# Raw-Bass fused four-layer kernel: stencil, per-sample LoRA and category matmul folded into one matrix, block-decomposed masked attention pooling

A Trainium2 kernel in raw Bass, reviewed for correctness before it was run.

## The reference

~~~python
import numpy as np
import jax
import jax.numpy as jnp
def _softmax(x, axis=-1):
    return jax.nn.softmax(x, axis=axis)
def _gelu(x):
    return jax.nn.gelu(x, approximate=True)
def _silu(x):
    return jax.nn.silu(x)
def _sigmoid(x):
    return jax.nn.sigmoid(x)
def _layernorm(x, axis=-1, eps=1e-05):
    m = jnp.mean(x, axis=axis, keepdims=True)
    v = jnp.var(x, axis=axis, keepdims=True)
    return (x - m) / jnp.sqrt(v + eps)
def _scatter_add(tgt, idx, src, axis=0):
    return tgt.at[idx].add(src)
def _segment_sum(src, seg, n):
    return jax.ops.segment_sum(src, seg, n)
kernel_name = 'mk_cond_resid_d4_seqx_r2_3679d4'
def setup_inputs(seed: int=0):
    np.random.seed(seed)
    _w = jnp.asarray
    def _rec_inputs():
        import jax
        import jax.numpy as jnp
        _rk = jax.random.key(seed)
        x = 0.5 + 0.2887 * jax.random.normal(jax.random.fold_in(_rk, 1), (2, 2048, 512), jnp.float32)
        _lenS = 2048 - jax.random.randint(jax.random.fold_in(_rk, 7), (2,), 0, max(1, 2048 // 4) + 1, jnp.int32)
        _lenS2 = 2048 - jax.random.randint(jax.random.fold_in(_rk, 8), (2,), 0, max(1, 2048 // 4) + 1, jnp.int32)
        condB_zX = jax.random.uniform(jax.random.fold_in(_rk, 11), (2,), jnp.float32, 0.0, 0.983423)
        condB_zY = jax.random.uniform(jax.random.fold_in(_rk, 12), (2,), jnp.float32, 0.0, 0.979075)
        condB_zR = jax.random.uniform(jax.random.fold_in(_rk, 13), (2,), jnp.float32, 0.0, 0.9968)
        itok_B_0_3 = jax.random.randint(jax.random.fold_in(_rk, 14), (2,), 0, 4, jnp.int32)
        itok_B_0_30 = jax.random.randint(jax.random.fold_in(_rk, 15), (2,), 0, 31, jnp.int32)
        itok_B_0_2 = jax.random.randint(jax.random.fold_in(_rk, 16), (2,), 0, 3, jnp.int32)
        return (x, condB_zX, condB_zY, condB_zR, itok_B_0_3, itok_B_0_30, itok_B_0_2)
    x, condB_zX, condB_zY, condB_zR, itok_B_0_3, itok_B_0_30, itok_B_0_2 = _rec_inputs()
    def _L0_cond_setup():
        import jax, jax.numpy as jnp
        import numpy as np
        key = jax.random.key(seed)
        k1, k2, k3, k4 = jax.random.split(key, 4)
        B, H, W = (64, 512, 512)
        return {'y': jax.random.uniform(k1, (B, H, W), dtype=jnp.float32), 'zX': jax.random.uniform(k2, (B, 1), dtype=jnp.float32), 'zY': jax.random.uniform(k3, (B, 1), dtype=jnp.float32), 'zR': jax.random.uniform(k4, (B, 1), dtype=jnp.float32), 'dx': 1, 'dy': 1}
    _L0_cond_all = _L0_cond_setup()
    _L0_cond_in = {k: v for k, v in _L0_cond_all.items() if k in ()}
    del _L0_cond_all
    def _L1_cond_setup():
        import jax, jax.numpy as jnp
        import numpy as np
        D = 512
        RANK = 16
        ALPHA = 16.0
        SCALING = ALPHA / RANK
        N_LANG = 4
        B, S = (32, 1024)
        key = jax.random.key(seed)
        k1, k2, k3, k4, k5 = jax.random.split(key, 5)
        x = jax.random.normal(k1, (B, S, D), dtype=jnp.float32)
        language_ids = jax.random.randint(k2, (B,), 0, N_LANG, dtype=jnp.int32)
        lora_A = jax.random.normal(k3, (N_LANG, RANK, D), dtype=jnp.float32) * 0.02
        lora_B = jax.random.normal(k4, (N_LANG, D, RANK), dtype=jnp.float32) * 0.02
        lang_embed = jax.random.normal(k5, (N_LANG, D), dtype=jnp.float32) * 0.02
        return {'x': x, 'language_ids': language_ids, 'lora_A': lora_A, 'lora_B': lora_B, 'lang_embed': lang_embed}
    _L1_cond_all = _L1_cond_setup()
    _L1_cond_in = {k: v for k, v in _L1_cond_all.items() if k in ('lora_A', 'lora_B', 'lang_embed')}
    del _L1_cond_all
    def _L2_cond_setup():
        import jax, jax.numpy as jnp
        import numpy as np
        C, I, O = (32, 512, 512)
        B, T = (64, 256)
        key = jax.random.key(seed)
        kx, kc, kw, kb = jax.random.split(key, 4)
        x = jax.random.normal(kx, (B, T, I), dtype=jnp.float32)
        cat_ids = jax.random.randint(kc, (B,), 0, C)
        W = 0.02 * jax.random.normal(kw, (C, I, O), dtype=jnp.float32)
        b = jnp.zeros((C, O), dtype=jnp.float32)
        return {'x': x, 'cat_ids': cat_ids, 'W': W, 'b': b}
    _L2_cond_all = _L2_cond_setup()
    _L2_cond_in = {k: v for k, v in _L2_cond_all.items() if k in ('W', 'b')}
    del _L2_cond_all
    def _L3_cond_setup():
        import jax, jax.numpy as jnp
        import numpy as np
        NEG_INF = -1e+30
        key = jax.random.key(seed)
        k1, k2, k3, k4, k5 = jax.random.split(key, 5)
        B, S, D, A = (16, 512, 512, 128)
        hidden = jax.random.normal(k1, (B, S, D), dtype=jnp.float32)
        W1 = jax.random.normal(k2, (D, A), dtype=jnp.float32) / np.sqrt(D)
        b1 = jax.random.normal(k3, (A,), dtype=jnp.float32) * 0.01
        v = jax.random.normal(k4, (A,), dtype=jnp.float32) / np.sqrt(A)
        prompt_type_ids = jax.random.randint(k5, (B,), 0, 3, dtype=jnp.int32)
        return {'hidden': hidden, 'W1': W1, 'b1': b1, 'v': v, 'prompt_type_ids': prompt_type_ids}
    _L3_cond_all = _L3_cond_setup()
    _L3_cond_in = {k: v for k, v in _L3_cond_all.items() if k in ('W1', 'b1', 'v')}
    del _L3_cond_all
    return {'x': x, 'condB_zX': condB_zX, 'condB_zY': condB_zY, 'condB_zR': condB_zR, 'itok_B_0_3': itok_B_0_3, 'itok_B_0_30': itok_B_0_30, 'itok_B_0_2': itok_B_0_2, 'L1_cond_lora_A': _L1_cond_in['lora_A'], 'L1_cond_lora_B': _L1_cond_in['lora_B'], 'L1_cond_lang_embed': _L1_cond_in['lang_embed'], 'L2_cond_W': _L2_cond_in['W'], 'L2_cond_b': _L2_cond_in['b'], 'L3_cond_W1': _L3_cond_in['W1'], 'L3_cond_b1': _L3_cond_in['b1'], 'L3_cond_v': _L3_cond_in['v']}
def reference(x, condB_zX, condB_zY, condB_zR, itok_B_0_3, itok_B_0_30, itok_B_0_2, L1_cond_lora_A, L1_cond_lora_B, L1_cond_lang_embed, L2_cond_W, L2_cond_b, L3_cond_W1, L3_cond_b1, L3_cond_v):
    import jax
    import jax.numpy as jnp
    def _L0_cond_ref(y, zX, zY, zR, dx, dy):
        import jax, jax.numpy as jnp
        import numpy as np
        yp_x = jnp.pad(y, ((0, 0), (0, 0), (1, 1)), mode='reflect')
        lap_x = (yp_x[:, :, :-2] - 2.0 * y + yp_x[:, :, 2:]) / (dx * dx)
        yp_y = jnp.pad(y, ((0, 0), (1, 1), (0, 0)), mode='reflect')
        lap_y = (yp_y[:, :-2, :] - 2.0 * y + yp_y[:, 2:, :]) / (dy * dy)
        du_dt = zX[:, :, None] * lap_x + zY[:, :, None] * lap_y + zR[:, :, None] * y * (1.0 - y)
        return du_dt
    def _L1_cond_ref(x, language_ids, lora_A, lora_B, lang_embed):
        import jax, jax.numpy as jnp
        import numpy as np
        D = 512
        RANK = 16
        ALPHA = 16.0
        SCALING = ALPHA / RANK
        N_LANG = 4
        B, S = (32, 1024)
        A = lora_A[language_ids]
        Bm = lora_B[language_ids]
        emb = lang_embed[language_ids]
        t = jnp.einsum('bsd,brd->bsr', x, A)
        lora_out = jnp.einsum('bsr,bdr->bsd', t, Bm) * SCALING
        return lora_out + emb[:, None, :]
    def _L2_cond_ref(x, cat_ids, W, b):
        import jax, jax.numpy as jnp
        import numpy as np
        C, I, O = (32, 512, 512)
        B, T = (64, 256)
        selected_W = W[cat_ids]
        selected_b = b[cat_ids]
        if x.ndim == 2:
            return jnp.einsum('bi,bio->bo', x, selected_W) + selected_b
        return jnp.einsum('bti,bio->bto', x, selected_W) + selected_b[:, None, :]
    def _L3_cond_ref(hidden, W1, b1, v, prompt_type_ids):
        import jax, jax.numpy as jnp
        import numpy as np
        NEG_INF = -1e+30
        B, S, D = hidden.shape
        attn_in = jnp.tanh(jnp.einsum('bsd,da->bsa', hidden, W1) + b1)
        scores = jnp.einsum('bsa,a->bs', attn_in, v)
        idx = jnp.arange(S)
        j = idx[:, None]
        l = idx[None, :]
        prefix_m = l <= j
        postfix_m = l >= j
        cloze_m = l != j
        pt = prompt_type_ids[:, None, None]
        mask = jnp.where(pt == 0, prefix_m[None], jnp.where(pt == 1, postfix_m[None], cloze_m[None]))
        masked_scores = jnp.where(mask, scores[:, None, :], NEG_INF)
        p = jax.nn.softmax(masked_scores, axis=-1)
        cnt = jnp.sum(mask, axis=-1).astype(hidden.dtype)
        pooled = jnp.einsum('bjl,bld->bjd', p, hidden) / cnt[..., None]
        return pooled
    x = x + _L0_cond_ref(x, condB_zX[:, None], condB_zY[:, None], condB_zR[:, None], 1, 1)
    x = x + _L1_cond_ref(x, itok_B_0_3, L1_cond_lora_A, L1_cond_lora_B, L1_cond_lang_embed)
    x = x + _L2_cond_ref(x, itok_B_0_30, L2_cond_W, L2_cond_b)
    x = x + _L3_cond_ref(x, L3_cond_W1, L3_cond_b1, L3_cond_v, itok_B_0_2)
    return x
_drawn_inputs = setup_inputs
def setup_inputs(seed=0):
    import zlib
    import numpy as np
    out = dict(_drawn_inputs(seed))
    spreads = {'L2_cond_b': (0.0, 0.1)}
    factors = {}
    for name, (base, spread) in spreads.items():
        noise = np.random.default_rng([zlib.crc32(name.encode()), seed]).standard_normal(out[name].shape)
        drawn = base * np.exp(spread * noise) if base else spread * noise
        out[name] = jnp.asarray(drawn.astype(out[name].dtype))
    for name, factor in factors.items():
        out[name] = (out[name] * factor).astype(out[name].dtype)
    return out
~~~

## The kernel

A first version; none has passed the check yet.

The kernel runs all four conditional residual layers in one program with hand-written semaphores. Layers 1 and 2 are folded per sample into one matrix G = (I + AᵀBᵀ)(I + W) plus a bias row, and G·W1 gives the attention projection straight from the stencil output. The pooling layer computes exact softmax weights only inside each 128-row diagonal block and represents every other block by its exp-weighted sum, scaled by exp(block max − row max). Large products run in float32r with hi/lo splitting, and a second SBUF arena reuses the first phase's space.

~~~python
from contextlib import ExitStack
import numpy as np
import concourse.bass as bass
from concourse import mybir
F32 = mybir.dt.float32
F32R = mybir.dt.float32r
I32 = mybir.dt.int32
ALU = mybir.AluOpType
ACT = mybir.ActivationFunctionType
AX_X = mybir.AxisListType.X
P = 128
NEG = -1.0e30
def fused_layers(nc, x, z_x, z_y, z_r, lang_ids, cat_ids, prompt_ids, lora_a, lora_b, lang_embed,
                 cat_w, cat_b, w1, b1, v, out):
    BATCH, S, D = x.shape
    RANK = lora_a.shape[1]
    ATT = w1.shape[1]
    KC = D // P
    T = 4
    ROWS = P * T
    GROUPS = S // ROWS
    NG = BATCH * GROUPS
    NBLK = S // P
    NHALF = T // 2
    H2 = D // 2
    W2 = D - H2 + 2
    assert (KC, NBLK, RANK, ATT) == (4, 16, 16, P) and T == KC
    with ExitStack() as ctx:
        def sb(name, shape, dt=F32):
            return ctx.enter_context(nc.sbuf_tensor(name, shape, dt))
        def sem(name):
            return ctx.enter_context(nc.semaphore(name))
        x3 = sb("x3", [P, BATCH * NBLK, D])
        ident = sb("ident", [P, P])
        below = sb("below", [P, P])
        above = sb("above", [P, P])
        ones = sb("ones", [P, P])
        rep = sb("rep", [NBLK, P])
        sel_f = sb("sel_f", [P, P])
        sel_c = sb("sel_c", [P, P], F32R)
        row_no = sb("row_no", [P, NBLK], I32)
        row_nof = sb("row_nof", [P, NBLK])
        zs = sb("zs", [P, 3, BATCH])
        coef = sb("coef", [P, 3, BATCH])
        pid_i = sb("pid_i", [P, BATCH], I32)
        pidf = sb("pidf", [P, BATCH])
        kind = sb("kind", [P, 3, BATCH])
        pen = sb("pen", [P, 3, BATCH])
        cab = sb("cab", [P, 2, BATCH])
        count = sb("count", [P, BATCH, NBLK])
        mask = sb("mask", [P, BATCH, P])
        bm = sb("bm", [NBLK, BATCH, NBLK])
        bmt = sb("bmt", [NBLK, BATCH, NBLK])
        idx = sb("idx", [1, 2 * BATCH], I32)
        vec_rows = sb("vec_rows", [BATCH * KC + 2, P])
        vec = sb("vec", [P, BATCH * KC + 2])
        sc = sb("sc", [P, BATCH, NBLK])
        arena = (nc.sbuf_base + 63) // 64 * 64
        at = [arena]
        def sb_at(name, shape, dt=F32):
            t = nc.alloc_sbuf_tensor_at(name, shape, dt, offset=at[0])
            at[0] += (int(np.prod(shape[1:])) * 4 + 63) // 64 * 64
            return t
        y = [sb_at(f"y{i}", [P, T + 2, D + 2]) for i in range(2)]
        quad = [sb_at(f"quad{i}", [P, NHALF, D]) for i in range(2)]
        lap = sb_at("lap", [P, NHALF, D])
        x1 = [sb_at(f"x1_{i}", [P, NHALF, D]) for i in range(2)]
        xt_hi = [sb_at(f"xt_hi{i}", [P, KC, ROWS], F32R) for i in range(2)]
        xt_lo = [sb_at(f"xt_lo{i}", [P, KC, ROWS], F32R) for i in range(2)]
        g_hi = [sb_at(f"g_hi{b}", [P, KC, D], F32R) for b in range(BATCH)]
        g_lo = [sb_at(f"g_lo{b}", [P, KC, D], F32R) for b in range(BATCH)]
        gw_hi = [sb_at(f"gw_hi{b}", [P, KC, ATT], F32R) for b in range(BATCH)]
        gw_lo = [sb_at(f"gw_lo{b}", [P, KC, ATT], F32R) for b in range(BATCH)]
        w1_sb = sb_at("w1_sb", [P, KC, ATT])
        cbias = [sb_at(f"cbias{b}", [P, D]) for b in range(BATCH)]
        a_st = sb_at("a_st", [P, D], F32R)
        b_st = sb_at("b_st", [P, D], F32R)
        ct = sb_at("ct", [P, KC])
        pbias = sb_at("pbias", [P, BATCH])
        h_t = [sb_at(f"h_t{i}", [P, ROWS]) for i in range(2)]
        end1 = at[0]
        wg = x3[:, 24:24 + KC, :]
        gt = x3[:, 28:28 + KC, :]
        l1w = [x3[:, 22 + b, :].rearrange("p (c m) -> p c m", c=KC) for b in range(BATCH)]
        a_raw = [x3[:, 20 + b, :] for b in range(BATCH)]
        b_bc = [x3[:, 18 + b, :] for b in range(BATCH)]
        b_raw = [x3[:, 17, b * KC * RANK:(b + 1) * KC * RANK].rearrange("p (c r) -> p c r", c=KC)
                 for b in range(BATCH)]
        at[0] = arena
        xh = sb_at("xh", [P, NBLK, D + 2], F32R)
        xl = sb_at("xl", [P, NBLK, D + 2], F32R)
        pf = sb_at("pf", [P, NBLK, P])
        ph = sb_at("ph", [P, NBLK, P], F32R)
        pl = sb_at("pl", [P, NBLK, P], F32R)
        uf = sb_at("uf", [P, NBLK, P])
        us = sb_at("us", [P, NBLK, P], F32R)
        ew = sb_at("ew", [P, NBLK * P], F32R)
        cs = sb_at("cs", [P, D + 2], F32R)
        ot = [sb_at(f"ot{i}", [P, D]) for i in range(4)]
        selq = sb_at("selq", [NBLK, NBLK, P], F32R)
        s16 = sb_at("s16", [NBLK, P])
        pmx = sb_at("pmx", [NBLK, P + 1])
        sfx = sb_at("sfx", [NBLK, P + 1])
        mrow = sb_at("mrow", [NBLK, P])
        nmh = sb_at("nmh", [NBLK, P], F32R)
        nml = sb_at("nml", [NBLK, P], F32R)
        diagb = sb_at("diagb", [NBLK, NBLK])
        xb16 = sb_at("xb16", [NBLK, NBLK])
        tmp16 = sb_at("tmp16", [NBLK, NBLK])
        be = sb_at("be", [NBLK, 1])
        esub = sb_at("esub", [P, NBLK])
        e_f = sb_at("e_f", [P, NBLK])
        e_hi = sb_at("e_hi", [P, NBLK], F32R)
        e_lo = sb_at("e_lo", [P, NBLK], F32R)
        bmb = sb_at("bmb", [P, NBLK])
        zc = sb_at("zc", [P, NBLK])
        rz = sb_at("rz", [P, NBLK])
        assert max(at[0], end1) <= nc.sbuf_usable_end, (at[0], end1)
        out_ps = [ctx.enter_context(nc.psum_tensor(f"out_ps{i}", [P, 2, 512], F32)) for i in range(2)]
        sum_ps = ctx.enter_context(nc.psum_tensor("sum_ps", [P, 2, 512], F32))
        sc_ps = ctx.enter_context(nc.psum_tensor("sc_ps", [P, 512], F32))
        misc = ctx.enter_context(nc.psum_tensor("misc", [P, 512], F32))
        main_ps = [out_ps[0][:, 0, :], out_ps[0][:, 1, :], out_ps[1][:, 0, :]]
        pre_ps = out_ps[1][:, 1, :]
        tr_ps = [sum_ps[:, 0, :], sum_ps[:, 1, :]]
        nm_ps = [sc_ps, misc]
        idx_loaded = sem("idx_loaded")
        small_loaded = sem("small_loaded")
        w_loaded = [sem(f"w_loaded{b}") for b in range(BATCH)]
        y_loaded = [sem(f"y_loaded{i}") for i in range(2)]
        out_stored = [sem(f"out_stored{i}") for i in range(4)]
        pool_step = sem("pool_step")
        consts_made = sem("consts_made")
        zeroed = sem("zeroed")
        pads_made = sem("pads_made")
        dve_step = sem("dve_step")
        coef_made = sem("coef_made")
        vec_made = sem("vec_made")
        l0_step = sem("l0_step")
        lhs_built = sem("lhs_built")
        quad_made = sem("quad_made")
        transposed = sem("transposed")
        hi_made = sem("hi_made")
        lo_made = sem("lo_made")
        pre_made = sem("pre_made")
        tanh_made = sem("tanh_made")
        main_made = sem("main_made")
        x3_made = sem("x3_made")
        score_made = sem("score_made")
        piece_made = sem("piece_made")
        piece_hi = sem("piece_hi")
        piece_read = sem("piece_read")
        soft_pe = sem("soft_pe")
        soft_dve = sem("soft_dve")
        e_made = sem("e_made")
        ew_made = sem("ew_made")
        nm_made = sem("nm_made")
        arg_made = sem("arg_made")
        exp_made = sem("exp_made")
        wts_made = sem("wts_made")
        xh_made = sem("xh_made")
        xl_made = sem("xl_made")
        sums_made = sem("sums_made")
        cs_hi = sem("cs_hi")
        cs_made = sem("cs_made")
        pooled = sem("pooled")
        out_made = sem("out_made")
        N_SMALL = 7 + BATCH
        N_WLOAD = 7
        def y_loads(n):
            g = n % GROUPS
            return (3 if g == 0 else 1) + (3 if g == GROUPS - 1 else 1) + 1
        def y_count(n):
            return 16 * sum(y_loads(m) for m in range(n % 2, n + 1, 2))
        block = ctx.enter_context(nc.Block())
        @block.sync
        def _(sp):
            def load_group(n):
                b, g = divmod(n, GROUPS)
                r0 = g * ROWS
                t, s = y[n % 2], y_loaded[n % 2]
                if n >= 2:
                    sp.wait_ge(l0_step, 10 * (n - 1))
                sp.dma_start(t[:, 1:T + 1, 1:D + 1],
                             x[b, r0:r0 + ROWS, :].rearrange("(p t) d -> p t d", t=T)).then_inc(s, 16)
                if g == 0:
                    sp.dma_start(t[0:1, 0, 1:D + 1], x[b, 1:2, :]).then_inc(s, 16)
                    sp.dma_start(t[1:16, 0, 1:D + 1],
                                 x[b, T - 1:T - 1 + 15 * T, :].rearrange("(p t) d -> p t d", t=T)[:, 0, :]
                                 ).then_inc(s, 16)
                    sp.dma_start(t[16:P, 0, 1:D + 1],
                                 x[b, 16 * T - 1:ROWS - 1, :].rearrange("(p t) d -> p t d", t=T)[:, 0, :]
                                 ).then_inc(s, 16)
                else:
                    sp.dma_start(t[:, 0, 1:D + 1],
                                 x[b, r0 - 1:r0 - 1 + ROWS, :].rearrange("(p t) d -> p t d", t=T)[:, 0, :]
                                 ).then_inc(s, 16)
                if g == GROUPS - 1:
                    sp.dma_start(t[P - 1:P, T + 1, 1:D + 1], x[b, S - 2:S - 1, :]).then_inc(s, 16)
                    sp.dma_start(t[P - 16:P - 1, T + 1, 1:D + 1],
                                 x[b, S - 16 * T + T:S, :].rearrange("(p t) d -> p t d", t=T)[:, 0, :]
                                 ).then_inc(s, 16)
                    sp.dma_start(t[0:P - 16, T + 1, 1:D + 1],
                                 x[b, r0 + T:r0 + T + (P - 16) * T, :].rearrange("(p t) d -> p t d", t=T)[:, 0, :]
                                 ).then_inc(s, 16)
                else:
                    sp.dma_start(t[:, T + 1, 1:D + 1],
                                 x[b, r0 + T:r0 + T + ROWS, :].rearrange("(p t) d -> p t d", t=T)[:, 0, :]
                                 ).then_inc(s, 16)
            def load_weights(b):
                cat = sp.value_load(idx[0:1, b:b + 1], min_val=0, max_val=cat_w.shape[0] - 1)
                lang = sp.value_load(idx[0:1, BATCH + b:BATCH + b + 1], min_val=0, max_val=lora_a.shape[0] - 1)
                if b:
                    sp.wait_ge(piece_read, 13 * (b - 1) + 10)
                sp.dma_start(wg, cat_w[bass.ds(cat, 1)].rearrange("a (c p) o -> p (a c) o", p=P)
                             ).then_inc(w_loaded[b], 16)
                sp.dma_start(b_raw[b], lora_b[bass.ds(lang, 1)].rearrange("a (c p) r -> p (a c) r", p=P)
                             ).then_inc(w_loaded[b], 16)
                if b == 0:
                    sp.wait_ge(zeroed, 1)
                for i in range(4):
                    sp.dma_start(a_raw[b][32 * i:32 * i + RANK, :],
                                 lora_a[bass.ds(lang, 1)].rearrange("a r d -> (a r) d")
                                 ).then_inc(w_loaded[b], 16)
                sp.dma_start(b_bc[b], cat_b[bass.ds(cat, 1)].to_broadcast([P, D])).then_inc(w_loaded[b], 16)
            def load_embed(b):
                lang = sp.value_load(idx[0:1, BATCH + b:BATCH + b + 1], min_val=0, max_val=lora_a.shape[0] - 1)
                sp.dma_start(vec_rows[b * KC:(b + 1) * KC, :],
                             lang_embed[bass.ds(lang, 1)].rearrange("a (c p) -> (a c) p", p=P)
                             ).then_inc(small_loaded, 16)
            sp.dma_start(idx[0:1, 0:BATCH], cat_ids.rearrange("(a n) -> a n", a=1)).then_inc(idx_loaded, 16)
            sp.dma_start(idx[0:1, BATCH:2 * BATCH], lang_ids.rearrange("(a n) -> a n", a=1)).then_inc(idx_loaded, 16)
            load_group(0)
            sp.wait_ge(idx_loaded, 32)
            load_weights(0)
            for b in range(BATCH):
                load_embed(b)
            load_group(1)
            load_weights(1)
            for n in range(2, NG):
                load_group(n)
        @block.gpsimd
        def _(pool):
            steps = [0]
            def step(ins):
                steps[0] += 1
                ins.then_inc(pool_step, 1)
            step(pool.memset(ident[:], 0.0))
            step(pool.memset(below[:], 0.0))
            step(pool.memset(above[:], 0.0))
            step(pool.memset(sel_f[:], 0.0))
            step(pool.memset(rep[:], 0.0))
            pool.wait_ge(pool_step, steps[0])
            step(pool.affine_select(out=ident[:], in_=ident[:], compare_op=ALU.not_equal, fill=1.0,
                                    base=0, pattern=[[-1, P]], channel_multiplier=1))
            step(pool.affine_select(out=below[:], in_=below[:], compare_op=ALU.is_ge, fill=1.0,
                                    base=0, pattern=[[-1, P]], channel_multiplier=1))
            step(pool.affine_select(out=above[:], in_=above[:], compare_op=ALU.is_ge, fill=1.0,
                                    base=0, pattern=[[1, P]], channel_multiplier=-1))
            step(pool.affine_select(out=sel_f[:], in_=sel_f[:], compare_op=ALU.not_equal, fill=1.0,
                                    base=-RANK, pattern=[[0, P]], channel_multiplier=1))
            step(pool.affine_select(out=rep[:].rearrange("q (a m) -> q a m", m=NBLK),
                                    in_=rep[:].rearrange("q (a m) -> q a m", m=NBLK),
                                    compare_op=ALU.not_equal, fill=1.0,
                                    base=0, pattern=[[0, P // NBLK], [-1, NBLK]], channel_multiplier=1))
            step(pool.memset(ones[:], 1.0))
            step(pool.iota(row_no[:], [[P, NBLK]], base=1, channel_multiplier=1))
            pool.wait_ge(pool_step, steps[0])
            step(pool.affine_select(out=sel_f[:], in_=sel_f[:], compare_op=ALU.not_equal, fill=1.0,
                                    base=-(32 + RANK), pattern=[[0, P]], channel_multiplier=1))
            pool.wait_ge(pool_step, steps[0])
            pool.tensor_copy(row_nof[:], row_no[:]).then_inc(consts_made, 1)
            for n in range(NG):
                pool.wait_ge(y_loaded[n % 2], y_count(n))
                pool.tensor_copy(y[n % 2][:, 1:T + 1, 0:D + 2:D + 1],
                                 y[n % 2][:, 1:T + 1, 2:D:D - 3]).then_inc(pads_made, 1)
        @block.scalar
        def _(act):
            for dst, src in ((w1_sb[:], w1.rearrange("(c p) a -> p c a", p=P)),
                             (zs[:, 0, :], z_x.rearrange("(a n) -> a n", a=1).to_broadcast([P, BATCH])),
                             (zs[:, 1, :], z_y.rearrange("(a n) -> a n", a=1).to_broadcast([P, BATCH])),
                             (zs[:, 2, :], z_r.rearrange("(a n) -> a n", a=1).to_broadcast([P, BATCH])),
                             (pid_i[:], prompt_ids.rearrange("(a n) -> a n", a=1).to_broadcast([P, BATCH])),
                             (vec_rows[BATCH * KC:BATCH * KC + 1, :], b1.rearrange("(a n) -> a n", a=1)),
                             (vec_rows[BATCH * KC + 1:BATCH * KC + 2, :], v.rearrange("(a n) -> a n", a=1))):
                act.dma_start(dst, src).then_inc(small_loaded, 16)
            def make_quad(n, h):
                b = n // GROUPS
                if n == 0 and h == 0:
                    act.wait_ge(coef_made, 1)
                act.wait_ge(pads_made, n + 1)
                if n:
                    act.wait_ge(l0_step, 10 * (n - 1) + 5 * (h + 1))
                act.activation(quad[h][:], y[n % 2][:, 1 + NHALF * h:1 + NHALF * (h + 1), 1:D + 1],
                               ACT.Identity, bias=coef[:, 1, b:b + 1], scale=coef[:, 0, b:b + 1]
                               ).then_inc(quad_made, 1)
            def split_hi(n, c):
                act.wait_ge(transposed, KC * n + c + 1)
                if n >= 2:
                    act.wait_ge(main_made, T * (n - 1))
                act.activation(xt_hi[n % 2][:, c, :], tr_ps[c % 2], ACT.Copy).then_inc(hi_made, 1)
            def piece(b, i):
                if i == 0 or i == 11:
                    act.wait_ge(piece_made, 13 * b + i + 1)
                    if i == 0:
                        if b:
                            act.wait_ge(piece_read, 13 * (b - 1) + 6)
                        act.activation(b_st[:], misc[:], ACT.Copy).then_inc(piece_hi, 1)
                    else:
                        act.activation(gw_hi[b][:].rearrange("p c a -> p (c a)"), misc[:], ACT.Copy
                                       ).then_inc(piece_hi, 1)
                elif 2 <= i < 6:
                    act.wait_ge(piece_read, 13 * b + i + 1)
                    act.activation(g_hi[b][:, i - 2, :], wg[:, i - 2, :], ACT.Copy).then_inc(piece_hi, 1)
            def tanh(n):
                b = n // GROUPS
                act.wait_ge(pre_made, n + 1)
                act.wait_ge(piece_read, 13 * (b + 1))
                if n >= 2:
                    act.wait_ge(score_made, n - 1)
                act.activation(h_t[n % 2][:], pre_ps, ACT.Tanh, bias=pbias[:, b:b + 1]).then_inc(tanh_made, 1)
            for n in range(2):
                for h in range(2):
                    make_quad(n, h)
                if n == 0:
                    piece(0, 0)
                    for c in range(KC):
                        split_hi(0, c)
            for i in range(1, 13):
                piece(0, i)
            for n in range(NG):
                if n + 1 < NG:
                    for c in range(KC):
                        split_hi(n + 1, c)
                if n + 2 < NG:
                    for h in range(2):
                        make_quad(n + 2, h)
                tanh(n)
                if n < 4:
                    for i in PIECES[n]:
                        piece(1, i)
            for b in range(BATCH):
                for q in range(NBLK):
                    if b == 0 and q == 0:
                        act.wait_ge(score_made, NG)
                    if b:
                        act.wait_ge(pooled, NBLK * (b - 1) + q + 1)
                    act.activation(xh[:, q, 0:D], x3[:, b * NBLK + q, :], ACT.Copy).then_inc(xh_made, 1)
                    if q == 5:
                        act.wait_ge(soft_dve, 3 * b + 3)
                        act.activation(e_f[:], esub[:], ACT.Exp).then_inc(e_made, 1)
                for j in range(4):
                    c = slice(4 * j, 4 * j + 4)
                    act.wait_ge(arg_made, 4 * b + j + 1)
                    act.activation(pf[:, c, :], pf[:, c, :], ACT.Exp).then_inc(exp_made, 1)
                    act.activation(uf[:, c, :], uf[:, c, :], ACT.Exp).then_inc(exp_made, 1)
                    act.wait_ge(exp_made, 16 * b + 4 * j + 2)
                    act.activation(ph[:, c, :], pf[:, c, :], ACT.Copy).then_inc(exp_made, 1)
                    act.activation(us[:, c, :], uf[:, c, :], ACT.Copy).then_inc(exp_made, 1)
                act.wait_ge(sums_made, b + 1)
                act.activation(cs[:, 0:H2], sum_ps[:, 0, 0:H2], ACT.Copy).then_inc(cs_hi, 1)
                act.activation(cs[:, H2:D + 2], sum_ps[:, 1, 0:W2], ACT.Copy).then_inc(cs_hi, 1)
        @block.tensor
        def _(pe):
            def piece(b, i):
                k = 13 * b + i
                if k:
                    pe.wait_ge(piece_read, k)
                if i == 0:
                    pe.wait_ge(lhs_built, b + 1)
                    if b == 0:
                        pe.wait_ge(vec_made, 1)
                    for c in range(KC):
                        m = pe.matmul(misc[:], l1w[b][:, c, :], wg[:, c, :], start=(c == 0), stop=(c == KC - 1))
                elif i == 1:
                    m = pe.matmul(misc[:], sel_c[:], b_st[:], start=True, stop=True)
                elif i < 6:
                    c = i - 2
                    m = pe.matmul(misc[:], a_st[:, c * P:(c + 1) * P], b_st[:], start=True, stop=True)
                elif i < 10:
                    mc = i - 6
                    for c in range(KC):
                        m = pe.transpose(misc[:, c * P:(c + 1) * P], wg[:, c, mc * P:(mc + 1) * P], ident[:])
                elif i == 10:
                    for c in range(KC):
                        m = pe.matmul(misc[:, c:c + 1], cbias[b][0:1, c * P:(c + 1) * P], ones[0:1, 0:1],
                                      start=True, stop=True)
                elif i == 11:
                    for c in range(KC):
                        for mc in range(KC):
                            m = pe.matmul(misc[:, c * P:(c + 1) * P], gt[:, mc, c * P:(c + 1) * P],
                                          w1_sb[:, mc, :], start=(mc == 0), stop=(mc == KC - 1))
                else:
                    for mc in range(KC):
                        m = pe.matmul(misc[:, 0:1], w1_sb[:, mc, :], ct[:, mc:mc + 1],
                                      start=(mc == 0), stop=(mc == KC - 1))
                m.then_inc(piece_made, 1)
            def transpose_group(n):
                pe.wait_ge(l0_step, 10 * (n + 1))
                for c in range(KC):
                    k = KC * n + c
                    if k >= 2:
                        pe.wait_ge(lo_made, k - 1)
                    rows = tr_ps[c % 2].rearrange("d (p t) -> d t p", t=T)
                    for t in range(T):
                        m = pe.transpose(rows[:, t, :], x1[t // NHALF][:, t % NHALF, c * P:(c + 1) * P], ident[:])
                    m.then_inc(transposed, 1)
            def three(out, hi, lo, r_hi, r_lo, first, last):
                pe.matmul(out, hi, r_hi, start=first, stop=False)
                pe.matmul(out, hi, r_lo, start=False, stop=False)
                return pe.matmul(out, lo, r_hi, start=False, stop=last)
            def pre_group(n):
                b, i = n // GROUPS, n % 2
                pe.wait_ge(lo_made, KC * (n + 1))
                if n:
                    pe.wait_ge(tanh_made, n)
                for c in range(KC):
                    m = three(pre_ps, gw_hi[b][:, c, :], gw_lo[b][:, c, :], xt_hi[i][:, c, :], xt_lo[i][:, c, :],
                              c == 0, c == KC - 1)
                m.then_inc(pre_made, 1)
            def main_block(n, k):
                b, i, blk = n // GROUPS, n % 2, T * n + k
                if blk >= 3:
                    pe.wait_ge(x3_made, blk - 2)
                rows = slice(k * P, (k + 1) * P)
                for c in range(KC):
                    m = three(main_ps[blk % 3], xt_hi[i][:, c, rows], xt_lo[i][:, c, rows],
                              g_hi[b][:, c, :], g_lo[b][:, c, :], c == 0, c == KC - 1)
                m.then_inc(main_made, 1)
            def score_group(n):
                pe.wait_ge(tanh_made, n + 1)
                for k in range(T):
                    m = pe.matmul(sc_ps[:, T * n + k:T * n + k + 1], h_t[n % 2][:, k * P:(k + 1) * P],
                                  vec[:, BATCH * KC + 1:BATCH * KC + 2], start=True, stop=True)
                m.then_inc(score_made, 1)
            pe.wait_ge(consts_made, 1)
            pe.wait_ge(small_loaded, 16 * N_SMALL)
            pe.transpose(misc[:, 0:BATCH * KC + 2], vec_rows[:], ident[0:BATCH * KC + 2, 0:BATCH * KC + 2]
                         ).then_inc(soft_pe, 1)
            piece(0, 0)
            transpose_group(0)
            for i in range(1, 13):
                piece(0, i)
            for n in range(NG):
                if n + 1 < NG:
                    transpose_group(n + 1)
                if n == 0:
                    pe.wait_ge(piece_read, 13)
                if n == GROUPS:
                    pe.wait_ge(piece_read, 26)
                pre_group(n)
                todo = list(PIECES[n]) if n < 4 else []
                for k in range(T):
                    main_block(n, k)
                    if todo:
                        piece(1, todo.pop(0))
                while todo:
                    piece(1, todo.pop(0))
                score_group(n)
            for b in range(BATCH):
                pe.wait_ge(soft_dve, 3 * b + 1)
                pe.transpose(misc[0:NBLK, 0:P], sc[:, b, :], ident[:]).then_inc(soft_pe, 1)
                pe.wait_ge(soft_dve, 3 * b + 2)
                pe.matmul(misc[:, 0:NBLK], ones[0:NBLK, :], diagb[:], start=True, stop=True)
                pe.matmul(misc[:, NBLK:2 * NBLK], rep[:], xb16[:], start=True, stop=True).then_inc(soft_pe, 1)
                pe.wait_ge(soft_dve, 3 * b + 3)
                for j in range(4):
                    if j >= 2:
                        pe.wait_ge(arg_made, 4 * b + j - 1)
                    for k in range(4):
                        q = 4 * j + k
                        o = nm_ps[j % 2][:, k * P:(k + 1) * P]
                        pe.matmul(o, selq[:, q, :], nmh[:], start=True, stop=False)
                        m = pe.matmul(o, selq[:, q, :], nml[:], start=False, stop=True)
                    m.then_inc(nm_made, 1)
                pe.wait_ge(ew_made, b + 1)
                for q in range(NBLK):
                    pe.wait_ge(xl_made, NBLK * b + q + 1)
                    lhs = ew[:, q * P:(q + 1) * P]
                    for r, x_part in enumerate((xh, xl)):
                        st, en = q == 0 and r == 0, q == NBLK - 1 and r == 1
                        pe.matmul(sum_ps[:, 0, 0:H2], lhs, x_part[:, q, 0:H2], start=st, stop=en)
                        m = pe.matmul(sum_ps[:, 1, 0:W2], lhs, x_part[:, q, H2:D + 2], start=st, stop=en)
                m.then_inc(sums_made, 1)
                pe.wait_ge(wts_made, 2 * (4 * b + 4))
                for q in range(NBLK):
                    blk = NBLK * b + q
                    if blk >= 2:
                        pe.wait_ge(out_made, blk - 1)
                    o = out_ps[blk % 2]
                    for lhs, rhs, st in ((ph[:, q, :], xh, True), (ph[:, q, :], xl, False), (pl[:, q, :], xh, False)):
                        pe.matmul(o[:, 0, 0:H2], lhs, rhs[:, q, 0:H2], start=st, stop=False)
                        pe.matmul(o[:, 1, 0:W2], lhs, rhs[:, q, H2:D + 2], start=st, stop=False)
                    if q == 0:
                        pe.wait_ge(cs_made, b + 1)
                    pe.matmul(o[:, 0, 0:H2], us[:, q, :], cs[:, 0:H2], start=False, stop=True)
                    pe.matmul(o[:, 1, 0:W2], us[:, q, :], cs[:, H2:D + 2], start=False, stop=True
                              ).then_inc(pooled, 1)
        @block.vector
        def _(dve):
            chain = [0]
            def link(ins):
                chain[0] += 1
                ins.then_inc(dve_step, 1)
                dve.wait_ge(dve_step, chain[0])
            def setup():
                for b in range(BATCH):
                    link(dve.memset(l1w[b], 0.0))
                for b in range(BATCH):
                    m = dve.memset(a_raw[b], 0.0)
                    link(m)
                dve.engine_nop().then_inc(zeroed, 1)
                dve.wait_ge(consts_made, 1)
                dve.wait_ge(small_loaded, 16 * N_SMALL)
                link(dve.tensor_scalar(coef[:, 0, :], zs[:, 2, :], -1.0, None, ALU.mult))
                link(dve.tensor_tensor(coef[:, 2, :], zs[:, 0, :], zs[:, 1, :], ALU.add))
                link(dve.tensor_scalar(coef[:, 2, :], coef[:, 2, :], -2.0, 1.0, ALU.mult, ALU.add))
                dve.tensor_tensor(coef[:, 1, :], coef[:, 2, :], zs[:, 2, :], ALU.add).then_inc(coef_made, 1)
            def setup_masks():
                link(dve.tensor_copy(sel_c[:], sel_f[:]))
                link(dve.tensor_copy(pidf[:], pid_i[:]))
                link(dve.tensor_scalar(kind[:, 0, :], pidf[:], 0.0, None, ALU.is_equal))
                link(dve.tensor_scalar(kind[:, 1, :], pidf[:], 1.0, None, ALU.is_equal))
                link(dve.tensor_tensor(kind[:, 2, :], kind[:, 0, :], kind[:, 1, :], ALU.add))
                link(dve.tensor_scalar(kind[:, 2, :], kind[:, 2, :], -1.0, 1.0, ALU.mult, ALU.add))
                link(dve.tensor_scalar(pen[:, 0, :], kind[:, 1, :], NEG, None, ALU.mult))
                link(dve.tensor_scalar(pen[:, 1, :], kind[:, 2, :], NEG, None, ALU.mult))
                link(dve.tensor_scalar(pen[:, 2, :], kind[:, 0, :], NEG, None, ALU.mult))
                link(dve.tensor_tensor(cab[:, 0, :], kind[:, 0, :], kind[:, 1, :], ALU.subtract))
                link(dve.tensor_scalar(cab[:, 1, :], kind[:, 1, :], float(S + 1), None, ALU.mult))
                link(dve.scalar_tensor_tensor(cab[:, 1, :], kind[:, 2, :], float(S - 1), cab[:, 1, :],
                                              ALU.mult, ALU.add))
                for b in range(BATCH):
                    link(dve.tensor_scalar(count[:, b, :], row_nof[:], cab[:, 0, b:b + 1], cab[:, 1, b:b + 1],
                                           ALU.mult, ALU.add))
                    link(dve.tensor_scalar(mask[:, b, :], below[:], pen[:, 0, b:b + 1], None, ALU.mult))
                    link(dve.scalar_tensor_tensor(mask[:, b, :], ident[:], pen[:, 1, b:b + 1], mask[:, b, :],
                                                  ALU.mult, ALU.add))
                    link(dve.scalar_tensor_tensor(mask[:, b, :], above[:], pen[:, 2, b:b + 1], mask[:, b, :],
                                                  ALU.mult, ALU.add))
                    n = NBLK
                    for m, lo, hi in ((bm, 0, 2), (bmt, 2, 0)):
                        link(dve.tensor_scalar(m[:, b, :], below[0:n, 0:n], pen[0:n, lo, b:b + 1], None, ALU.mult))
                        link(dve.scalar_tensor_tensor(m[:, b, :], above[0:n, 0:n], pen[0:n, hi, b:b + 1], m[:, b, :],
                                                      ALU.mult, ALU.add))
                        link(dve.scalar_tensor_tensor(m[:, b, :], ident[0:n, 0:n], NEG, m[:, b, :],
                                                      ALU.mult, ALU.add))
            def build_lhs(b):
                dve.wait_ge(w_loaded[b], 16 * N_WLOAD)
                for i in range(4):
                    link(dve.tensor_copy(l1w[b][:, :, 32 * i:32 * i + RANK], b_raw[b]))
                for i in range(4):
                    link(dve.tensor_copy(l1w[b][:, :, 32 * i + RANK:32 * i + RANK + 1],
                                         vec[:, KC * b:KC * (b + 1)].rearrange("p (c o) -> p c o", o=1)))
                if b:
                    dve.wait_ge(piece_made, 13 * (b - 1) + 6)
                link(dve.tensor_copy(a_st[:], a_raw[b]))
                link(dve.tensor_tensor(a_st[64:P, :], a_raw[b][64:P, :], a_st[64:P, :].bitcast(F32), ALU.subtract))
                for c in range(KC):
                    d = wg[:, c, c * P:(c + 1) * P]
                    m = dve.tensor_tensor(d, d, ident[:], ALU.add)
                m.then_inc(lhs_built, 1)
            def piece(b, i):
                k = 13 * b + i
                dve.wait_ge(piece_made, k + 1)
                if i == 0:
                    dve.wait_ge(piece_hi, 6 * b + 1)
                    for s in (32, 96):
                        m = dve.tensor_tensor(b_st[s:s + 32, :], misc[s:s + 32, :], b_st[s:s + 32, :].bitcast(F32),
                                              ALU.subtract)
                elif i == 1:
                    m = dve.tensor_tensor(cbias[b][:], misc[:], b_bc[b], ALU.add)
                elif i < 6:
                    m = dve.tensor_tensor(wg[:, i - 2, :], misc[:], wg[:, i - 2, :], ALU.add)
                elif i < 10:
                    m = dve.tensor_copy(gt[:, i - 6, :], misc[:])
                elif i == 10:
                    m = dve.tensor_copy(ct[:], misc[:, 0:KC])
                elif i == 11:
                    dve.wait_ge(piece_hi, 6 * b + 6)
                    m = dve.tensor_tensor(gw_lo[b][:].rearrange("p c a -> p (c a)"), misc[:],
                                          gw_hi[b][:].rearrange("p c a -> p (c a)").bitcast(F32), ALU.subtract)
                else:
                    m = dve.tensor_tensor(pbias[:, b:b + 1], misc[:, 0:1], vec[:, BATCH * KC:BATCH * KC + 1], ALU.add)
                m.then_inc(piece_read, 1)
                if 2 <= i < 6:
                    dve.wait_ge(piece_hi, 6 * b + i)
                    link(dve.tensor_tensor(g_lo[b][:, i - 2, :], wg[:, i - 2, :], g_hi[b][:, i - 2, :].bitcast(F32),
                                           ALU.subtract))
            def stencil(n, h, o):
                b = n // GROUPS
                t = y[n % 2]
                r = 1 + NHALF * h
                k = 10 * n + 5 * h
                if o:
                    dve.wait_ge(l0_step, k + o)
                if o == 0:
                    if k:
                        dve.wait_ge(l0_step, k)
                    dve.wait_ge(pads_made, n + 1)
                    m = dve.tensor_tensor(lap[:], t[:, r:r + NHALF, 0:D], t[:, r:r + NHALF, 2:D + 2], ALU.add)
                elif o == 1:
                    dve.wait_ge(quad_made, 2 * n + h + 1)
                    m = dve.tensor_tensor(quad[h][:], quad[h][:], t[:, r:r + NHALF, 1:D + 1], ALU.mult)
                elif o == 2:
                    m = dve.scalar_tensor_tensor(lap[:], lap[:], zs[:, 0, b:b + 1], quad[h][:], ALU.mult, ALU.add)
                elif o == 3:
                    m = dve.tensor_tensor(quad[h][:], t[:, r - 1:r - 1 + NHALF, 1:D + 1],
                                          t[:, r + 1:r + 1 + NHALF, 1:D + 1], ALU.add)
                else:
                    if n:
                        dve.wait_ge(transposed, KC * n)
                    m = dve.scalar_tensor_tensor(x1[h][:], quad[h][:], zs[:, 1, b:b + 1], lap[:], ALU.mult, ALU.add)
                m.then_inc(l0_step, 1)
            def split_lo(n, c):
                dve.wait_ge(hi_made, KC * n + c + 1)
                if n >= 2:
                    dve.wait_ge(main_made, T * (n - 1))
                dve.tensor_tensor(xt_lo[n % 2][:, c, :], tr_ps[c % 2], xt_hi[n % 2][:, c, :].bitcast(F32),
                                  ALU.subtract).then_inc(lo_made, 1)
            def take_block(n, k):
                blk = T * n + k
                dve.wait_ge(main_made, blk + 1)
                dve.tensor_tensor(x3[:, blk, :], main_ps[blk % 3], cbias[n // GROUPS][:], ALU.add
                                  ).then_inc(x3_made, 1)
            setup()
            dve.wait_ge(soft_pe, 1)
            dve.tensor_copy(vec[:], misc[:, 0:BATCH * KC + 2]).then_inc(vec_made, 1)
            dve.wait_ge(vec_made, 1)
            build_lhs(0)
            for h in range(2):
                for o in range(5):
                    stencil(0, h, o)
            setup_masks()
            piece(0, 0)
            for c in range(KC):
                split_lo(0, c)
            todo = [(h, o) for h in range(2) for o in range(5)]
            for i in range(1, 13):
                piece(0, i)
                if todo:
                    stencil(1, *todo.pop(0))
            for n in range(NG):
                if n + 1 < NG:
                    for c in range(KC):
                        split_lo(n + 1, c)
                ops = [(h, o) for h in range(2) for o in range(5)] if n + 2 < NG else []
                todo = list(PIECES[n]) if n < 4 else []
                if n == 0:
                    build_lhs(1)
                for k in range(T):
                    for _ in range(3 if k % 2 == 0 else 2):
                        if ops:
                            stencil(n + 2, *ops.pop(0))
                    take_block(n, k)
                    if todo:
                        piece(1, todo.pop(0))
                while todo:
                    piece(1, todo.pop(0))
            dve.wait_ge(score_made, NG)
            link(dve.memset(ew[:].bitcast(F32), 0.0))
            link(dve.tensor_copy(selq[:], ident[0:NBLK, 0:NBLK].rearrange("k (q o) -> k q o", o=1)
                                 .to_broadcast([NBLK, NBLK, P])))
            link(dve.memset(xh[:, :, D:D + 2].bitcast(F32), 1.0))
            link(dve.memset(xl[:, :, D:D + 2].bitcast(F32), 0.0))
            link(dve.memset(pmx[:, 0:1], NEG))
            link(dve.memset(sfx[:, P:P + 1], NEG))
            link(dve.tensor_copy(sc[:].rearrange("p b q -> p (b q)"), sc_ps[:, 0:BATCH * NBLK]))
            for b in range(BATCH):
                dve.engine_nop().then_inc(soft_dve, 1)
                dve.wait_ge(soft_pe, 2 * b + 2)
                link(dve.tensor_copy(s16[:], misc[0:NBLK, 0:P]))
                link(dve.tensor_tensor_scan(pmx[:, 1:P + 1], s16[:], s16[:], NEG, ALU.max, ALU.max))
                link(dve.tensor_tensor_scan(sfx[:, P - 1::-1], s16[:, P - 1::-1], s16[:, P - 1::-1], NEG,
                                            ALU.max, ALU.max))
                if b:
                    dve.wait_ge(soft_pe, 2 * b + 1)
                link(dve.tensor_scalar(diagb[:], ident[0:NBLK, 0:NBLK], pmx[:, P:P + 1], None, ALU.mult))
                dve.tensor_scalar(xb16[:], bm[:, b, :], pmx[:, P:P + 1], None, ALU.add).then_inc(soft_dve, 1)
                dve.wait_ge(soft_pe, 2 * b + 3)
                link(dve.tensor_tensor(esub[:], sc[:, b, :], misc[:, 0:NBLK], ALU.subtract))
                link(dve.tensor_copy(bmb[:], misc[:, NBLK:2 * NBLK]))
                link(dve.tensor_tensor(tmp16[:], misc[0:NBLK, 0:NBLK], bmt[:, b, :], ALU.add))
                link(dve.reduce_max(be[:], tmp16[:], AX_X))
                link(dve.tensor_scalar(mrow[:], pmx[:, 0:P], pen[0:NBLK, 0, b:b + 1], be[:], ALU.add, ALU.max))
                link(dve.scalar_tensor_tensor(mrow[:], sfx[:, 1:P + 1], pen[0:NBLK, 2, b:b + 1], mrow[:],
                                              ALU.add, ALU.max))
                link(dve.scalar_tensor_tensor(mrow[:], s16[:], pen[0:NBLK, 1, b:b + 1], mrow[:], ALU.add, ALU.max))
                if b:
                    dve.wait_ge(nm_made, 4 * b)
                link(dve.tensor_scalar(nmh[:], mrow[:], -1.0, None, ALU.mult))
                dve.scalar_tensor_tensor(nml[:], mrow[:], -1.0, nmh[:].bitcast(F32), ALU.mult, ALU.subtract
                                         ).then_inc(soft_dve, 1)
                dve.wait_ge(e_made, b + 1)
                link(dve.tensor_copy(e_hi[:], e_f[:]))
                link(dve.tensor_tensor(e_lo[:], e_f[:], e_hi[:].bitcast(F32), ALU.subtract))
                if b:
                    dve.wait_ge(sums_made, b)
                for i in range(4):
                    link(dve.tensor_copy(ew[:, 32 * i::P + 1], e_hi[:].bitcast(F32)))
                    m = dve.tensor_copy(ew[:, 32 * i + NBLK::P + 1], e_lo[:].bitcast(F32))
                    if i < 3:
                        link(m)
                m.then_inc(ew_made, 1)
                def low_part(q):
                    dve.wait_ge(xh_made, NBLK * b + q + 1)
                    dve.tensor_tensor(xl[:, q, 0:D], x3[:, b * NBLK + q, :], xh[:, q, 0:D].bitcast(F32),
                                      ALU.subtract).then_inc(xl_made, 1)
                for j in range(4):
                    c = slice(4 * j, 4 * j + 4)
                    dve.wait_ge(nm_made, 4 * b + j + 1)
                    if b and j == 0:
                        dve.wait_ge(pooled, NBLK * b)
                    for k in range(4):
                        dve.scalar_tensor_tensor(pf[:, 4 * j + k, :], nm_ps[j % 2][:, k * P:(k + 1) * P],
                                                 sc[:, b, 4 * j + k:4 * j + k + 1], mask[:, b, :], ALU.add, ALU.add)
                    dve.tensor_tensor(uf[:, c, :], nm_ps[j % 2][:].rearrange("p (q i) -> p q i", q=4),
                                      bmb[:, c].rearrange("p (q o) -> p q o", o=1).to_broadcast([P, 4, P]),
                                      ALU.add).then_inc(arg_made, 1)
                    for q in range(4 * j, 4 * j + 4):
                        low_part(q)
                for j in range(4):
                    c = slice(4 * j, 4 * j + 4)
                    dve.wait_ge(exp_made, 16 * b + 4 * j + 4)
                    dve.tensor_tensor(pl[:, c, :], pf[:, c, :], ph[:, c, :].bitcast(F32), ALU.subtract
                                      ).then_inc(wts_made, 1)
                    dve.tensor_tensor(us[64:P, c, :], uf[64:P, c, :], us[64:P, c, :].bitcast(F32), ALU.subtract
                                      ).then_inc(wts_made, 1)
                dve.wait_ge(cs_hi, 2 * b + 2)
                for s in (32, 96):
                    for half, lo, n in ((0, 0, H2), (1, H2, W2)):
                        m = dve.tensor_tensor(cs[s:s + 32, lo:lo + n], sum_ps[s:s + 32, half, 0:n],
                                              cs[s:s + 32, lo:lo + n].bitcast(F32), ALU.subtract)
                m.then_inc(cs_made, 1)
                for q in range(NBLK):
                    blk = NBLK * b + q
                    dve.wait_ge(pooled, blk + 1)
                    o = out_ps[blk % 2]
                    link(dve.tensor_tensor(zc[:, q:q + 1], o[:, 1, D - H2:D - H2 + 1], count[:, b, q:q + 1], ALU.mult))
                    link(dve.reciprocal(rz[:, q:q + 1], zc[:, q:q + 1]))
                    if blk >= 4:
                        dve.wait_ge(out_stored[blk % 4], 16 * (blk // 4))
                    dve.scalar_tensor_tensor(ot[blk % 4][:].rearrange("p (a d) -> p a d", a=2), o[:, :, 0:H2],
                                             rz[:, q:q + 1],
                                             x3[:, blk, :].rearrange("p (a d) -> p a d", a=2), ALU.mult, ALU.add
                                             ).then_inc(out_made, 1)
        @block.sync
        def _(sp):
            for blk in range(BATCH * NBLK):
                b, q = divmod(blk, NBLK)
                sp.wait_ge(out_made, blk + 1)
                sp.dma_start(out[b, q * P:(q + 1) * P, :], ot[blk % 4][:]).then_inc(out_stored[blk % 4], 16)
            for i in range(4):
                sp.wait_ge(out_stored[i], 16 * (BATCH * NBLK // 4))
PIECES = [(0, 1), (2, 3, 4, 5), (6, 7, 8, 9), (10, 11, 12)]
_INS = ["x", "condB_zX", "condB_zY", "condB_zR", "itok_B_0_3", "itok_B_0_30", "itok_B_0_2", "L1_cond_lora_A",
        "L1_cond_lora_B", "L1_cond_lang_embed", "L2_cond_W", "L2_cond_b", "L3_cond_W1", "L3_cond_b1", "L3_cond_v"]
def kernel(**inputs):
    import concourse.bacc as bacc
    from concourse.bass_utils import run_bass_kernel_spmd
    nc = bacc.Bacc("TRN2", target_bir_lowering=False, num_devices=1)
    arrays, args = {}, []
    for name in _INS:
        a = np.ascontiguousarray(inputs[name])
        arrays[f"in_{name}"] = a
        args.append(nc.dram_tensor(f"in_{name}", a.shape, mybir.dt.from_np(a.dtype), kind="ExternalInput").ap())
    shape = tuple(inputs["x"].shape)
    args.append(nc.dram_tensor("out", shape, F32, kind="ExternalOutput").ap())
    fused_layers(nc, *args)
    r = run_bass_kernel_spmd(nc, [arrays], core_ids=[0])
    return r.results[0]["out"]
~~~

## The check

The check is the build for the chip, then a run in the instruction-level simulator with its race detector on. The run must end, and the outputs must be finite and agree with the reference within bounds. The ways it can end:

A. it passes
B. a data race: two accesses to the same memory (SBUF, PSUM or DRAM) that nothing orders, a PSUM bank conflict among them
C. a semaphore race: a wait that different increments can meet, or an increment or clear that is not ordered with a wait and can change what the wait sees
D. deadlock or hang: instructions wait on each other for ever, whether the build finds the cycle, the simulator stops, or the run times out
E. NaN or inf turns up in an output or on the way
F. wrong values: finite, but they differ from the reference by more than the check allows
G. a read of memory that was never written or still holds another tile's data, or an access out of bounds
H. the build refuses the kernel: no space, an operand or instruction that the hardware rules do not allow, or a check of the builder such as low-precision accumulation
I. the chip stops the program with an error

## The review, before the run

**SBUF and PSUM space.** The named tensors take about 71.6 KB per partition and the larger arena (phase 2) 137,344 B, so the end is near 208,960 B. That is under the roughly 208 KiB the Trainium skill's SBUF page gives as usable. PSUM is 2+2+2+1+1 = 8 banks.

**Stencil.**
- Halo row indices are right at both ends: row 1 and row S−2 are reflected, and 1988 is the first row for `t[P - 16:P - 1, T + 1`.
- `y_loads` gives 5 or 3 DMAs, matching the code; each slot sums to 256, and only full totals are waited on.
- Reload waits `l0_step >= 10*(n-1)`, which follows the pool, ACT and DVE reads of that slot.
- Corner pads are never written and never read.
- `quad[h]` is rewritten only after all five steps of the previous group's half.
- `x1` is rewritten after `transposed >= 4n`.

**Scratch inside x3.** Blocks 17–31 hold weights. The last piece for b=1 is read at n=3, and block 17 is first written at n=4. `load_weights(1)` waits `piece_read >= 10`. That covers the PE transposes, the ACT `g_hi` reads (through `piece_hi`) and the linked `g_lo` reads of `wg`.

**Pieces.** There are 13 `piece_read` and 6 `piece_hi` per sample, and the waits `6*b+1`, `6*b+i`, `6*b+6` match. `misc` is read by ACT, then by DVE, then rewritten by PE after `piece_read >= k`, so no two engines share the bank. `a_st` and `b_st` reuse waits for piece 5 of the previous sample.

**Main loop.**
- `tr_ps` reuse waits `lo_made >= k-1`, and DVE reads only after `hi_made`.
- `main_ps` has three banks with `x3_made >= blk-2`.
- `xt_hi` and `xt_lo` wait `main_made >= 4(n-1)`; `h_t` waits `score_made >= n-1`.
- PE, ACT and DVE orders agree through n=0..7. `build_lhs(1)` needs only `piece_read` 10, which has already been reached, so no cycle appears.

**Arena switch.** DVE and ACT both wait `score_made >= NG`. That follows every PE read, the last tanh and the last `y` use. Only blocks up to 28 of `x3` are covered by PE's `x3_made` waits. Blocks 29–31 are read for b=1 after `pooled`, which follows later DVE increments on an in-order engine.

**Softmax.**
- `soft_pe` is 1+2b and `soft_dve` is 3 per sample; both match their waits.
- `ew[:, 32*i + NBLK::P + 1]` has 16 elements even at i=3 (112 + 129·15 = 2047).
- The 32-row groups give hi·hi, hi·lo, lo·hi and lo·lo exactly once each.
- `bm`/`bmt` and the three penalties match prefix, postfix and cloze.
- Every row keeps a key at its maximum, so Z ≥ about 1 and no inf or NaN arises.
- `nm_ps` reuse waits `arg_made`. `ph`, `pl` and `us` are rewritten only after `pooled >= 16`.
- `xh[:, q]` for b=1 waits for that block's own pooling.
- `exp_made` is 16 per sample and `wts_made` 8, as waited.

**PSUM groups.** Each accumulation group in a bank finishes before the next `start` there, so the PSUM page's bit-clearing rule destroys nothing. Pooling and sums set start and stop once per bank.

**Output.** `ot` has four slots, each guarded by its own `out_stored` semaphore, and the tail waits 128 on each.

**Least trusted.** The builder's acceptance of the unusual forms:
- `memset(ew[:].bitcast(F32), 0.0)` and the `xh`/`xl` pad memsets write as float32 what PE later reads as float32r. Every other float32r operand comes from an instruction writing that dtype.
- The reversed slice `sfx[:, P - 1::-1]`.
- Overlapping `alloc_sbuf_tensor_at` arenas that rely on `nc.sbuf_base` having advanced.
- Two `@block.sync` bodies in one Block.

No line shown settles these. The dataflow itself closes everywhere it was traced.

A 48, B 8, C 3, D 4, E 3, F 6, G 2, H 25, I 1.

Forecast: A.

## The result

The version passed the check.

## Why

The run decides only that the whole program built, ended, raised no race and matched the reference. No earlier try or run with a part left out is shown. The orderings below are read from the code, and each slip named is not run.

**Start-up order on SP.** The sequence is `load_group(1)`, `load_weights(1)`, then groups 2 and up. `load_weights(1)` waits `piece_read >= 10`, which DVE raises in `piece(0, 9)`. By then DVE has done eight steps of `stencil(1, ...)`, which need `pads_made >= 2`, hence group 1's rows. Had `load_group(1)` stood after `load_weights(1)`, SP would wait on DVE and DVE on SP.

**Scratch inside `x3`.** `wg` serves both samples. `piece_read >= 10` follows the four transpose pieces, 6 to 9, that last read it, the `g_hi` copies (DVE waits `piece_hi` at `6 * b + i`) and the linked `g_lo` subtractions. A wait at 9 could let the new weights land under the transposes of piece 9. Sample 1's final piece is in `PIECES[3]`; block 17 is written at n = 4, k = 1, since 17 = 4·4 + 1, so the tiles go in after the weights are finished with.

**The `misc` bank.** For pieces 0 and 11 both ACT and DVE read it. DVE first waits `6 * b + 1` or `6 * b + 6`, and PE rewrites only after `piece_read >= k`. Without that DVE wait, the two engines could read one bank and quadrant at the same time. The Trainium skill's PSUM page calls that a collision even for two reads.

**Stencil buffers.** Every step after the first waits for the previous count on `l0_step`. `quad[h]` is remade after `10 * (n - 1) + 5 * (h + 1)`, past the fifth step, which still reads it. A threshold short by two would free it while the vertical sum was still to come.

**Arena reuse.** DVE and ACT pass `score_made >= NG` before writing phase-2 tensors. It follows PE's last matmul of phase 1, and through `tanh_made` the last `h_t` write. Waiting on the last `tanh_made` alone would leave PE's `h_t` reads unordered with the new tensors.

**Second sample's softmax.** `soft_pe` stands at 1 + 2b before sample b's own two increments, with the early transpose as the odd one, and `soft_dve` is 3 per sample. `xh[:, q]` waits for that block's `pooled`; `pf`, `uf` and `xl` wait for `pooled >= 16`; `ew` waits for `sums_made`. PE restarts `sum_ps` only after an earlier `cs_made` wait.

**Block sums.** Column `32 * i + q` of slab q carries `e_hi` and `32 * i + NBLK + q` carries `e_lo`. In `cs`, row groups 1 and 3 become residuals; in `us`, rows 64 and up do. The four groups therefore give the four hi/lo products once each. No row of the sums is left without an `e_hi` or `e_lo` column: 16 + 16 fills each 32-row group.

**Finite values.** Every query's maximum includes its permitted keys, so allowed exponents are about 0 or below. Masked terms near −1e30 give 0, and the denominator is about 1 or more.

**Accumulation.** Groups in one bank finish before the next `start`, and `sum_ps` and `out_ps` halves lie in separate banks.

**Builder forms.** Float32 memsets under float32r operands, the reversed scan, overlapping arenas and two `@block.sync` bodies were all accepted.

The evidence does not settle the margin of agreement with the reference, nor whether any single wait is necessary.

## On a chip

The pass does not show how float32r products round on the chip; none of the text shown gives that rounding, and the hi/lo splits depend on it. The Trainium skill's ScalarE page gives exp errors of up to 165 ULP measured on inputs in [1,2) and 187 computed from the tables over [-10,10]; errors of that kind in the shifted exponentials would go into the weights. A chip run of this kernel is not shown.

## The review in hindsight

The forecast of A was right. The deciding step was following each reused region to its last reader with a count: `piece_read >= 10` for `wg`, `score_made >= NG` for the arena, `pooled` for the second sample's operands.

Its main gap is in the hang trace. "PE, ACT and DVE orders agree through n=0..7" leaves out SP, whose order matters most at start-up. The sentence on `build_lhs(1)` says count 10 "has already been reached", but it does not show that DVE reaches it only through `stencil(1, ...)`, which needs `load_group(1)` placed ahead of `load_weights(1)` on SP. The conclusion held; that link was not written down.

The builder forms it trusted least were all accepted. The 25 percent on H reflected that nothing printed settled them, which was a fair statement of the limit.

## What to carry to other kernels

When a scratch region serves two phases or two samples, list every engine and DMA that reads or writes it, and check that the counts waited on before the rewrite stand after the completion of each of those accesses. In a program with several hand-ordered queues, put the DMA queue in the deadlock trace too, with the order of its loads against the steps that release its waits. Where two engines read the same PSUM bank, look for a wait between the reads, since the PSUM page counts read against read as a collision.
